# A change to a kernel

A Trainium2 kernel in Tile. Each change is traced through the code before it is run; then its result is given, and at the end why.

## The kernel

This version passes the check below. Parts that the changes do not touch are left out, as marked.

~~~python
import math
from contextlib import ExitStack
import concourse.bass as bass
import concourse.tile as tile
from concourse import mybir
from concourse.bass import ts
from concourse.masks import make_identity
from concourse._compat import with_exitstack
F32 = mybir.dt.float32
AF = mybir.ActivationFunctionType
ALU = mybir.AluOpType
AX = mybir.AxisListType
PSUM = bass.MemoryType.PSUM
DRAM = bass.MemoryType.DRAM
P = 128
LR = 0.001
EPS = 1e-5
TOP_K = 2
N_SHARED = 1
@with_exitstack
def kernel_body(
    ctx: ExitStack,
# ... lines 23 to 31 left out
    w_router_t: bass.AP,
    e_w1t: bass.AP,
    e_b1: bass.AP,
    e_w2t: bass.AP,
    e_b2: bass.AP,
    s_w1t: bass.AP,
# ... lines 38 to 43 left out
):
    nc = tc.nc
    B, S, D = x.shape
    NE = e_b2.shape[0]
    NFC = e_w1t.shape[2] // P
    NX = NE + 1
    NCH = S // P
    NT = B * NCH
    BLK = 4
    NBLK = NT // BLK
    BT = BLK * P
    NTOK = NT * P
    NTL = TOP_K * NTOK // P + NE - 1
    HW = D + 16
    WIN = 32
    ADV = 7
    AHD = ADV
    R = WIN * B
    Q = ADV * B
    C = R + AHD * B
    NR = S * B
    GL = 32
    TOL = 2.0 ** -15
    ALPHA = LR * 2.0 / (B * D)
    SCALE = 1.0 / math.sqrt(N_SHARED + TOP_K / NE)
    const = ctx.enter_context(tc.tile_pool(name="const", bufs=1))
    wpool = ctx.enter_context(tc.tile_pool(name="wpool", bufs=1))
    big = ctx.enter_context(tc.tile_pool(name="big", bufs=1))
    hpool = ctx.enter_context(tc.tile_pool(name="hpool", bufs=1))
    front = ExitStack()
    front.enter_context(tc.manual_schedule())
    ct_sb = const.tile([P, B], F32, name="ct_sb")
    nc.sync.dma_start(ct_sb, c_t)
    wmod_sb = const.tile([P, 6, D], F32, name="wmod_sb")
    nc.scalar.dma_start(wmod_sb, wmod.rearrange("p (m d) -> p m d", d=D))
    x_sb = big.tile([P, NT, D], F32, name="x_sb")
    half = NCH // BLK
    order = [b * half + i for i in range(half) for b in range(B)]
    def tok(ap, j):
        b, i = j // half, j % half
        return ap[b, i * BT:(i + 1) * BT, :].rearrange("(c p) d -> p c d", p=P)
    for j in order:
        nc.sync.dma_start(x_sb[:, ts(j, BLK), :], tok(x, j))
    wkv_sb = const.tile([P, 2 * D], F32, name="wkv_sb")
    nc.scalar.dma_start(wkv_sb, w_kv)
    wq_sb = const.tile([P, D], F32, name="wq_sb")
    nc.scalar.dma_start(wq_sb, w_q)
    a_bufs = [wpool.tile([P, D], F32, name=f"a{i}") for i in range(2)]
    c_bufs = [wpool.tile([P, D], F32, name=f"c{i}") for i in range(2)]
    u_bufs = [wpool.tile([P, D + 2], F32, name=f"u{i}") for i in range(2)]
    v_bufs = [wpool.tile([P, D + 1], F32, name=f"v{i}") for i in range(2)]
    def load_params(wa, wc, u, v, queue):
        queue.dma_start(wa, w1)
        queue.dma_start(u[:, D:D + 1], b1.rearrange("(p o) -> p o", o=1))
        queue.dma_start(wc, w2)
        queue.dma_start(v[:, 0:D], w2t)
        queue.dma_start(v[:, D:D + 1], b2.rearrange("(p o) -> p o", o=1))
    def half_bias(u):
        nc.vector.tensor_scalar(u[:, D + 1:D + 2], u[:, D:D + 1], 0.5, None, ALU.mult)
    def other(bufs, w):
        return bufs[0] if w is bufs[1] else bufs[1]
    load_params(a_bufs[0], c_bufs[0], u_bufs[0], v_bufs[0], nc.scalar)
    iw = const.tile([P, P + NE], F32, name="iw")
    ident, wr_sb = iw[:, 0:P], iw[:, P:P + NE]
    make_identity(nc, ident)
    halves = const.tile([P, 3], F32, name="halves")
# ... lines 110 to 112 left out
    ones = const.tile([P, P], F32, name="ones")
    nc.vector.memset(ones, 1.0)
    minus = const.tile([P, 1], F32, name="minus")
    nc.vector.memset(minus, -ALPHA)
    desc = const.tile([P, 1, NE], F32, name="desc")
    for e in range(NE):
        nc.vector.memset(desc[:, :, e:e + 1], float(NE - e))
    before = const.tile([P, WIN + ADV, B], F32, name="before")
    sw1 = const.tile([P, NFC * P], F32, name="sw1")
    sw2 = const.tile([P, NFC, D], F32, name="sw2")
    eb1 = const.tile([P, NX, NFC], F32, name="eb1")
    eb2 = const.tile([P, BLK, D], F32, name="eb2")
    I32 = mybir.dt.int32
    def iota(name, shape, pattern, base=0, mult=0):
        i = const.tile([P, *shape], I32, name=name + "_i")
        nc.gpsimd.iota(i, pattern=pattern, base=base, channel_multiplier=mult)
        f = const.tile([P, *shape], F32, name=name)
        nc.gpsimd.tensor_copy(f, i)
        return f
    tri = const.tile([P, P], F32, name="tri")
    ends = [const.tile([P, NE // 2 + NE], F32, name=f"ends{i}") for i in range(2)]
    eb1r = const.tile([P, P], F32, name="eb1r")
    wqT = const.tile([P, D], F32, name="wqT")
    ad_bufs = [const.tile([P, D + 1], F32, name=f"ad{i}") for i in range(2)]
    hm_bufs = [const.tile([P, R], F32, name=f"hm{i}") for i in range(2)]
    dl_bufs = [const.tile([P, D], F32, name=f"dl{i}") for i in range(2)]
    el_bufs = [const.tile([P, D], F32, name=f"el{i}") for i in range(2)]
    sums = const.tile([P, 3, 2, Q], F32, name="sums")
# ... lines 141 to 184 left out
    mod = const.tile([P, 6, B], F32, name="mod")
    gb_rep = const.tile([P, B, D], F32, name="gb_rep")
    mv = const.tile([P, NT], F32, name="mv")
    rstd = const.tile([P, NT], F32, name="rstd")
    def ln_stats(pool, j):
        st = pool.tile([P, BLK, 2, 3], F32, name="st")
# ... lines 191 to 195 left out
        both = pool.tile([P, BLK, 2], F32, name="both")
        half_ = pool.tile([P, BLK], F32, name="half_")
        var = pool.tile([P, BLK], F32, name="var")
# ... lines 199 to 205 left out
        g.tensor_tensor(
            rstd[:, c], var, halves[:, 2:3].to_broadcast([P, BLK]), ALU.pow
        )
    def ln_scaled(pool, j):
        xh = pool.tile([P, BLK, D], F32, name="xh")
        for i in range(BLK):
            c = j * BLK + i
            nc.vector.tensor_scalar(
                xh[:, i, :], x_sb[:, c, :], mv[:, c:c + 1], rstd[:, c:c + 1],
                ALU.subtract, ALU.mult,
            )
        return xh
    def ln_turned(pt, xh, j, shift, scale, dst):
        b = j // half
        for i in range(BLK):
            nc.tensor.transpose(pt[:, ts(i, P)], xh[:, i, :], ident)
        nc.scalar.activation(
            dst, pt, AF.Identity, bias=mod[:, shift, b:b + 1], scale=mod[:, scale, b:b + 1]
        )
    hT = hpool.tile([P, NBLK, BT], F32, name="hT")
    ffd = ctx.enter_context(tc.tile_pool(name="ffd", bufs=1, space=DRAM))
    h_sort = ffd.tile([NE * NTOK + P, HW], F32, name="h_sort")
    y_tab = ffd.tile([TOP_K * NTOK, D], F32, name="y_tab")
    e_all = ffd.tile([P, NE, 2 * NFC * P], F32, name="e_all")
    with tc.tile_pool(name="scanbig", bufs=1) as sbig, tc.tile_pool(
        name="kdram", bufs=1, space=DRAM
    ) as kdp, tc.tile_pool(name="s_sb", bufs=2) as sp_:
        kT = sbig.tile([P, S, B], F32, name="kT")
        vT = sbig.tile([P, S, B], F32, name="vT")
        k_dram = kdp.tile([(S + 2 * ADV) * B, D], F32, name="k_dram")
        k_tok = k_dram[0:S * B, :].rearrange("(s b) d -> b s d", b=B)
        g_dram = kdp.tile([NR, NR], F32, name="g_dram")
        kc = kT.rearrange("p s b -> p (s b)")
        vc = vT.rearrange("p s b -> p (s b)")
        PAIR = 2 * ADV - 1
        SHIFT = next(i for i in range(PAIR) if (S + WIN + i) % PAIR in (0, ADV - 1))
        def end(i):
            return (i + 1) * (ADV - 1) + (i + 1) // 2 - SHIFT
        def span(i):
            return min(max(0, end(i) - WIN), S), min(end(i), S)
        NI = next(i for i in range(S) if span(i)[0] == S)
        GI = next(i for i in range(NI) if span(i)[0])
        LG = NI - GI + 1
        PF = 6
        assert end(0) > 0 and span(NI - 1)[1] == S and end(NI) - WIN == S
        def group(g):
            o = span(GI + g - 1)[0]
            return o, span(GI + g)[0] - o
        def load_keys(c, queue):
            t, g0, g1 = k_rows[c % 2], c * GL, min((c + 1) * GL, LG)
# ... lines 256 to 267 left out
        def leaving(i):
            return k_rows[(i - GI) // GL % 2][:, (i - GI) % GL, :]
        def load_products(i, queue):
            (op, pe), (o, e) = span(i - 1), span(i)
            gm = sp_.tile([P, R], F32, name="gm", bufs=PF + 1)
            queue.dma_start(
                gm[0:(pe - op) * B, 0:(e - o) * B], g_dram[op * B:pe * B, o * B:e * B]
            )
            return gm
        k_rows = [sbig.tile([P, GL, D + 2], F32, name=f"k_row{i}") for i in range(2)]
        for i, eng in enumerate((nc.gpsimd, nc.vector)):
            eng.memset(k_rows[i], 0.0)
        FILL = 8
        blank = sbig.tile([P, FILL, HW], F32, name="blank")
        def fill(n):
            r0, r1 = n * P * FILL, min((n + 1) * P * FILL, NE * NTOK + P)
            nr = (r1 - r0) // P
            nc.sync.dma_start(
                h_sort[r0:r1, :].rearrange("(p r) d -> p r d", r=nr), blank[:, 0:nr, :]
            )
        def together(n):
            e, k = n // 2, n % 2
            nc.sync.dma_start(
                e_all[:, e, k * NFC * P:(k + 1) * NFC * P],
                e_w2t[:, e, :, :].rearrange("p c d -> p (c d)") if k else e_w1t[:, e, :],
            )
        early_work = [(together, n) for n in range(2 * NE)] + [
            (fill, n) for n in range(-(-(NE * NTOK + P) // (P * FILL)))
        ]
        ap_ = front.enter_context(tc.tile_pool(name="a_sb", bufs=2))
        aps = front.enter_context(tc.tile_pool(name="a_ps", bufs=2, space=PSUM))
        def bank(name, tag, shape, bufs=2):
            return aps.tile([P, *shape], F32, name=name, tag=tag, bufs=bufs)
        sc = ap_.tile([P, B], F32, name="sc", bufs=1)
        nc.scalar.activation(sc, minus.to_broadcast([P, B]), AF.Silu)
        nc.scalar.activation(sc, ct_sb, AF.Silu)
        for m0, m1 in ((0, 2), (2, 6)):
            pm = bank("pm", "r", [6, B])
            for m in range(m0, m1):
                nc.tensor.matmul(pm[:, m, :], lhsT=wmod_sb[:, m, :], rhs=sc, start=True, stop=True)
            if m0 == 0:
                ln_stats(ap_, order[0])
            else:
                ln_stats(ap_, order[1])
            nc.vector.tensor_copy(mod[:, m0:m1, :], pm[:, m0:m1, :])
            for m in (1, 4):
                if m0 <= m < m1:
                    nc.vector.tensor_scalar_add(mod[:, m, :], mod[:, m, :], 1.0)
        xhs = {}
        def project(j):
            b, s0 = j // half, (j % half) * BT
            for n in range(2):
                pk = bank("pk", "k", [BT], 4)
# ... lines 321 to 330 left out
            kr = ap_.tile([P, BLK, D], F32, name="kr")
            nc.vector.tensor_copy(kr, pr)
            nc.sync.dma_start(tok(k_tok, j), kr)
        GW = Q + R + P
        gw_bufs = [sp_.tile([P, P + GW], F32, name=f"gw{i}", bufs=1) for i in range(4)]
        flat = before.rearrange("p s b -> p (s b)")
        def multiply(r, pg):
            c0, c1 = r * P, min(r * P + GW, NR)
            nc.tensor.matmul(
                pg[:, 0:c1 - c0], lhsT=kc[:, c0:c0 + P], rhs=kc[:, c0:c1],
                start=True, stop=True,
            )
# ... lines 343 to 357 left out
        def gates():
            sgn = ap_.tile([P, 2, B], F32, name="sgn", bufs=1)
            mag = ap_.tile([P, 2, B], F32, name="mag", bufs=1)
            for i, m in enumerate((2, 5)):
                g, x_, y_ = mod[:, m, :], sgn[:, i, :], mag[:, i, :]
                nc.vector.tensor_scalar(x_, g, 0.0, 2.0, ALU.is_ge, ALU.mult)
                nc.vector.tensor_scalar(y_, g, -1.0, None, ALU.mult)
                nc.vector.tensor_tensor(y_, y_, g, ALU.max)
                nc.vector.tensor_scalar(
                    y_, y_, 0.25, SCALE if m == 5 else 1.0, ALU.max, ALU.mult
                )
                nc.vector.scalar_tensor_tensor(g, x_, -1.0, y_, ALU.add, ALU.mult)
        def gb_rows():
            pg = bank("pg", "t", [B, D])
            for b in range(B):
                dg = ap_.tile([P, P], F32, name="dg")
# ... lines 374 to 420 left out
        before = flat
# ... lines 422 to 424 left out
        with tc.tile_pool(name="s_ps", bufs=1, space=PSUM) as sps, tc.manual_schedule():
            def base(i, wa, alone):
                o, e = span(i)
                n = (min(e + AHD, S) - o) * B
                z = sps.tile([P, C + P], F32, name="z")
                nc.tensor.matmul(
                    z[:, 0:n], lhsT=wa, rhs=kc[:, o * B:o * B + n], start=True, stop=alone
                )
                return z
            def values(i, v):
                o, e = span(i)
                n = (e - o) * B
                vb = sp_.tile([P, R], F32, name="vb")
                nc.scalar.activation(
                    vb[:, 0:n], vc[:, o * B:o * B + n], AF.Identity, bias=v[:, D:D + 1],
                    scale=-1.0,
                )
                return vb
            def leave_u(i, dl):
                pu = sps.tile([P, 2 * D + 2], F32, name="pu")
                nc.tensor.matmul(
                    pu[:, 0:D + 2], lhsT=dl, rhs=leaving(i), start=True, stop=True
                )
                return pu
            def leave_v(ad, el):
                pv = sps.tile([P, 2 * D + 2], F32, name="pv")
                nc.tensor.matmul(pv[:, 0:D + 1], lhsT=el, rhs=ad, start=True, stop=True)
                return pv
            def update(bufs, w, p):
                new, n = other(bufs, w), w.shape[1]
                nc.vector.scalar_tensor_tensor(new, p[:, 0:n], -ALPHA, w, ALU.mult, ALU.add)
                return new
            def turn(p, w):
                nc.tensor.transpose(p[:, D + 2:2 * D + 2], w[:, 0:D], ident)
            def turned(bufs, w, p):
                new = other(bufs, w)
                nc.scalar.copy(new, p[:, D + 2:2 * D + 2])
                return new
            def add_changes(cur, old, n, m):
                sq = sp_.tile([P, 2, 2 * Q], F32, name="sq")
                va = sp_.tile([P, 2, Q], F32, name="va")
                ch = sp_.tile([P, 2, 2 * Q], F32, name="ch")
# ... lines 467 to 476 left out
            pt = sps.tile([P, 2 * D + 2], F32, name="pu")
# ... lines 478 to 483 left out
            for i in range(NI):
# ... lines 485 to 490 left out
                y = sps.tile([P, R + P], F32, name="y")
                da = sps.tile([P, D], F32, name="da")
                if prev:
                    ae_p, ad_p, er_p, dz_p, q_p = prev
                    nc.tensor.matmul(
                        z[:, 0:rn], lhsT=dz_p[0:ro, :], rhs=gms.pop(i)[0:ro, 0:rn],
                        start=False, stop=True,
                    )
                    nm = sp_.tile([P, R], F32, name="nm")
# ... lines 500 to 514 left out
                    )
                if i + PF < NI and i:
                    gms[i + PF] = load_products(i + PF, nc.sync)
                if early_work and i >= 9 and i % 3 == 0:
                    do, n = early_work.pop(0)
                    do(n)
                more = todo.pop(0) if todo else None
                if more is not None:
                    pk = sps.tile([P, GW], F32, name="pk")
# ... lines 524 to 528 left out
                ae = sp_.tile([P, 2, C], F32, name="ae", bufs=4)
                at, et = ae[:, 0, :], ae[:, 1, :]
                nc.scalar.activation(at[:, 0:rc], z[:, 0:rc], AF.Silu, bias=u[:, D:D + 1])
                th = sp_.tile([P, R], F32, name="th")
                nc.scalar.activation(
                    th[:, 0:rn], z[:, 0:rn], AF.Tanh, bias=u[:, D + 1:D + 2], scale=0.5
                )
                if more is not None:
                    masked(more, pk)
                mT = sp_.tile([P, R], F32, name="mT")
# ... lines 539 to 541 left out
                nc.tensor.matmul(
                    y[:, 0:rn], lhsT=wc, rhs=at[:, 0:rn], start=not prev, stop=True
                )
                ta = z[:, C:C + P]
# ... lines 546 to 548 left out
                if not last:
                    pg = sps.tile([P, 2, R], F32, name="pg")
# ... lines 551 to 557 left out
                tm = sps.tile([P, P], F32, name="tm")
# ... lines 559 to 568 left out
                dr = sp_.tile([P, D], F32, name="dr")
# ... lines 570 to 576 left out
                er = sp_.tile([P, D], F32, name="er")
                nc.scalar.copy(er[0:rn, :], y[0:rn, R:R + P])
                dz = sp_.tile([P, D], F32, name="dz")
# ... lines 580 to 588 left out
                if q:
                    turn(pv, v_new)
                    wc = turned(c_bufs, wc, pv)
                    u, v = u_new, v_new
                more = todo.pop(0) if todo else None
                if more is not None:
                    pk = sps.tile([P, GW], F32, name="pk")
                    multiply(more, pk)
                    masked(more, pk)
                if qn:
                    dl, el = dl_bufs[i % 2], el_bufs[i % 2]
                    nc.gpsimd.tensor_copy(dl[0:qn, :], dz[0:qn, :])
                    nc.gpsimd.tensor_copy(el[0:qn, :], er[0:qn, :])
                    if prev:
                        m = (span(i + 2)[0] - on) * B if i + 1 < NI else 0
                        add_changes(
                            ae[:, :, 0:qn + m], ae_p[:, :, q:q + qn + m], qn, m
                        )
                prev = (ae, ad, er, dz, q)
                c = (i - GI) // GL + 1
                if (i - GI) % GL == 1 and 1 < c and c * GL < LG:
                    load_keys(c, nc.sync)
            pu, pv = leave_u(NI, dl), leave_v(ad, el)
            u, v = update(u_bufs, u, pu), update(v_bufs, v, pv)
            turn(pu, u)
            turn(pv, v)
            wa, wc = turned(a_bufs, wa, pu), turned(c_bufs, wc, pv)
        assert not early_work
        flag = const.tile([1, 1], mybir.dt.int32, name="flag")
        with tc.tile_pool(name="f_sb", bufs=1) as fp, tc.tile_pool(
            name="f_ps", bufs=1, space=PSUM
        ) as fps:
            worst = fp.tile([P, 6], F32, name="worst")
            nc.vector.tensor_reduce(
                worst, sums.rearrange("p k v q -> p (k v) q"), AX.X, ALU.max
            )
            pf = fps.tile([1, 6, P], F32, name="pf")
            for k in range(6):
                nc.tensor.transpose(pf[:, k, :], worst[:, k:k + 1], ident)
            top = fp.tile([1, 6], F32, name="top")
            nc.vector.tensor_reduce(top, pf, AX.X, ALU.max)
            was, now, val = top[:, 2:4], top[:, 0:2], top[:, 4:6]
            ratio = fp.tile([1, 2], F32, name="ratio")
# ... lines 632 to 634 left out
            rest = fp.tile([1, 2], F32, name="rest")
            nc.vector.tensor_tensor(rest, now, ratio, ALU.mult)
            ok = fp.tile([1, 4], F32, name="ok")
# ... lines 638 to 643 left out
            nc.vector.tensor_scalar(flag, ok[:, 0:1], -1.0, 1.0, ALU.mult, ALU.add)
        again = nc.values_load(flag[0:1, 0:1], min_val=0, max_val=1)
        with tc.If(again > 0):
            load_params(wa, wc, u, v, nc.scalar)
            half_bias(u)
            with tc.tile_pool(name="o_sb", bufs=1) as op_, tc.tile_pool(
                name="o_ps", bufs=1, space=PSUM
            ) as ops:
                with tc.For_i(0, S, 1) as t:
                    kt = op_.tile([P, B], F32, name="kt")
                    nc.vector.tensor_copy(kt, kT[:, bass.ds(t, 1), :].rearrange("p s b -> p (s b)"))
                    vt = op_.tile([P, B], F32, name="vt")
                    nc.vector.tensor_copy(vt, vT[:, bass.ds(t, 1), :].rearrange("p s b -> p (s b)"))
                    pz = ops.tile([P, B], F32, name="pz1")
                    nc.tensor.matmul(pz, lhsT=wa, rhs=kt, start=True, stop=True)
                    a1 = op_.tile([P, B], F32, name="a1")
                    nc.scalar.activation(a1, pz, AF.Silu, bias=u[:, D:D + 1])
                    t1 = op_.tile([P, B], F32, name="t1")
                    nc.scalar.activation(t1, pz, AF.Tanh, bias=u[:, D + 1:D + 2], scale=0.5)
                    m1 = op_.tile([P, B], F32, name="m1")
                    nc.vector.scalar_tensor_tensor(m1, a1, 1.0, t1, ALU.subtract, ALU.mult)
                    d1 = op_.tile([P, B], F32, name="d1")
                    nc.vector.scalar_tensor_tensor(d1, a1, 1.0, m1, ALU.add, ALU.subtract)
                    py = ops.tile([P, B], F32, name="py1")
                    nc.tensor.matmul(py, lhsT=wc, rhs=a1, start=True, stop=True)
                    e1 = op_.tile([P, B], F32, name="e1")
# ... lines 670 to 672 left out
                    pt1 = ops.tile([B, 4, D], F32, name="pt1")
                    for k, src in enumerate((kt, a1, d1, e1)):
                        nc.tensor.transpose(pt1[:, k, :], src, ident)
                    r1 = op_.tile([B, 4, D + 1], F32, name="r1")
                    nc.vector.memset(r1, 1.0)
                    nc.vector.tensor_copy(r1[:, :, 0:D], pt1)
                    pd = ops.tile([B, D], F32, name="pd")
                    nc.tensor.matmul(pd, lhsT=e1, rhs=v[:, 0:D], start=True, stop=True)
                    z1 = op_.tile([B, D], F32, name="z1")
                    nc.vector.scalar_tensor_tensor(z1, pd, 0.5, r1[:, 2, 0:D], ALU.mult, ALU.mult)
                    pu1 = ops.tile([P, D + 2], F32, name="pu1")
# ... lines 684 to 687 left out
                    pv1 = ops.tile([P, 2 * D + 1], F32, name="pv1")
# ... lines 689 to 695 left out
                    for w, p in (
                        (wa, pu1[:, 0:D]), (u[:, D:D + 2], pu1[:, D:D + 2]),
                        (wc, pv1[:, 0:D]), (v, pv1[:, D:2 * D + 1]),
                    ):
                        nc.vector.scalar_tensor_tensor(w, p, -ALPHA, w, ALU.mult, ALU.add)
    ffn = ctx.enter_context(tc.tile_pool(name="ffn", bufs=1))
    with ExitStack() as stage, tc.tile_pool(
        name="e_pa", bufs=3, space=PSUM
    ) as pa, tc.tile_pool(name="e_py", bufs=2, space=PSUM) as epy, tc.tile_pool(
        name="e_pt", bufs=2, space=PSUM
    ) as ept, tc.tile_pool(name="e_pl", bufs=1, space=PSUM) as epl, tc.manual_schedule():
        def small(name, shape, dtype=F32):
            return ffn.tile([P, *shape], dtype, name=name)
        def bank(pool, name, tag, shape):
            return pool.tile([P, *shape], F32, name=name, tag=tag)
        def over_e(v_, n=BLK):
            return v_.unsqueeze(2).to_broadcast([P, n, NE])
        best = small("best", [TOP_K, NT])
        gate = small("gate", [TOP_K, NT])
        hs_all = [small(f"hs_all{j}", [NFC, BT]) for j in range(NBLK)]
        gT = small("gT", [NBLK, P])
        gpad = small("gpad", [NT, P // BLK])
        pl = small("pl", [NT, NE])
        taken = [small(f"taken{j}", [BLK, NE]) for j in range(NBLK)]
        carry = [small(f"carry{j}", [BLK, NE]) for j in range(NBLK + 1)]
        nc.vector.tensor_scalar(
            carry[0], region.unsqueeze(1).to_broadcast([P, BLK, NE]), 1.0 / P, None, ALU.mult
        )
        b2g = small("b2g", [B])
        nc.vector.tensor_tensor(
            b2g, v[:, D:D + 1].to_broadcast([P, B]), mod[:, 2, :], ALU.mult
        )
        pqw = bank(pa, "pqw", "a", [D])
        nc.tensor.matmul(pqw, lhsT=wqT, rhs=wa, start=True, stop=True)
        wqa = small("wqa", [D])
        nc.scalar.copy(wqa, pqw)
        nc.gpsimd.memset(gpad, 0.0)
        nc.gpsimd.memset(gpad[:, :, NE:NX], 1.0)
        qp = ExitStack()
        ep = qp.enter_context(tc.tile_pool(name="q_sb", bufs=2))
        HR = 5
        hrs = [ep.tile([P, BLK, TOP_K, HW], F32, name=f"hr{i}", bufs=1) for i in range(HR)]
        def ids(j, copy):
            copy(
                hrs[j % HR][:, :, :, D:HW],
                rowid[:, ts(j, BLK), :].unsqueeze(3).to_broadcast([P, BLK, TOP_K, HW - D]),
            )
        for j in range(HR):
            ids(j, nc.gpsimd.tensor_copy)
        aq, yq, pyts, mean, hits, ranks = {}, {}, {}, {}, {}, {}
        def mlp_a(j):
            pz = bank(pa, "pz", "a", [BT])
            nc.tensor.matmul(pz, lhsT=wqa, rhs=hT[:, j, :], start=True, stop=True)
            aq[j] = ep.tile([P, BT], F32, name="aq", bufs=6)
            nc.scalar.activation(aq[j], pz, AF.Silu, bias=u[:, D:D + 1])
        def mlp_b(j):
            b = j // half
            py = bank(epy, "pq", "y", [BT])
            nc.tensor.matmul(py, lhsT=wc, rhs=aq.pop(j), start=True, stop=True)
            yq[j] = ep.tile([P, BT], F32, name="yq")
            nc.scalar.activation(
                yq[j], py, AF.Identity, bias=b2g[:, b:b + 1], scale=mod[:, 2, b:b + 1]
            )
        def residual(j):
            pyts[j] = bank(ept, "pyt", "t", [BLK, D])
            y = yq.pop(j)
            for i in range(BLK):
                nc.tensor.transpose(pyts[j][:, i, :], y[:, ts(i, P)], ident)
        def added(j):
            xs = x_sb[:, ts(j, BLK), :]
            nc.vector.tensor_tensor(xs, pyts.pop(j), xs, ALU.add)
        def stats(j):
            st = ep.tile([P, BLK, 6], F32, name="st6")
            ag = ep.tile([P, BLK, 2], F32, name="ag")
            for i in range(BLK):
                nc.vector.bn_stats(st[:, i, :], x_sb[:, j * BLK + i, :])
            for i in range(BLK):
                nc.vector.bn_aggr(ag[:, i, :], st[:, i, :])
            var = ep.tile([P, BLK], F32, name="varq")
            nc.vector.tensor_scalar(var, ag[:, :, 1], EPS, None, ALU.add)
            r = [ep.tile([P, BLK], F32, name=f"r{i}") for i in range(2)]
            bits = ep.tile([P, BLK], I32, name="bits")
            nc.vector.tensor_single_scalar(bits, var.bitcast(I32), 1, ALU.arith_shift_right)
            nc.vector.tensor_scalar(
                r[0].bitcast(I32), bits, -1.0, float(0x5f3759df), ALU.mult, ALU.add
            )
            t = ep.tile([P, BLK], F32, name="tq")
            at = 0
            for _ in range(3):
                nc.vector.tensor_tensor(t, r[at], r[at], ALU.mult)
                nc.vector.scalar_tensor_tensor(t, t, -0.5, var, ALU.mult, ALU.mult)
                nc.vector.scalar_tensor_tensor(r[1 - at], t, 1.5, r[at], ALU.add, ALU.mult)
                at = 1 - at
            nm = ep.tile([P, BLK], F32, name="nmq")
            nc.vector.scalar_tensor_tensor(nm, ag[:, :, 0], -1.0, r[at], ALU.mult, ALU.mult)
            mean[j] = (nm, r[at])
        def turned_rows(j):
            nm, r = mean.pop(j)
            xh = ep.tile([P, BLK, D], F32, name="xh")
            for i in range(BLK):
                nc.scalar.activation(
                    xh[:, i, :], x_sb[:, j * BLK + i, :], AF.Identity, bias=nm[:, i:i + 1],
                    scale=r[:, i:i + 1],
                )
            ln_turned(bank(ept, "pt", "t", [BT]), xh, j, 3, 4, hT[:, j, :])
        def rows(j):
            if j >= HR:
                ids(j, nc.scalar.copy)
            ptrs = []
            for i in range(0, BLK, 2):
                ptr = bank(pa, "ptr", "a", [2, P + NE])
                for k in range(2):
                    nc.tensor.matmul(
                        ptr[:, k, :], lhsT=hT[:, j, ts(i + k, P)], rhs=iw,
                        start=True, stop=True,
                    )
                c = j * BLK + i
                nc.scalar.copy(pl[:, c:c + 2, :], ptr[:, :, P:P + NE])
                ptrs.append(ptr)
            for i in range(0, BLK, 2):
                nc.scalar.copy(
                    hrs[j % HR][:, i:i + 2, :, 0:D],
                    ptrs[i // 2][:, :, 0:P].unsqueeze(2).to_broadcast([P, 2, TOP_K, D]),
                )
        def choose(j):
            c = ts(j, BLK)
            hits[j] = ep.tile([P, TOP_K, BLK, NE], F32, name="hits")
            rest = pl[:, c, :]
            first = ep.tile([P, BLK], F32, name="first")
            for k in range(TOP_K):
# ... lines 826 to 831 left out
                if k + 1 < TOP_K:
                    left = ep.tile([P, BLK, NE], F32, name="left")
# ... lines 834 to 840 left out
        def rank(j):
            rk = bank(epl, "rk", "l", [BLK, NE])
            nc.tensor.matmul(rk, lhsT=tri, rhs=taken[j], start=True, stop=False)
            for d in range(1, BLK):
                nc.tensor.matmul(
                    rk[:, d:BLK, :], lhsT=ones, rhs=taken[j][:, 0:BLK - d, :],
                    start=False, stop=False,
                )
            nc.tensor.matmul(rk, lhsT=ones, rhs=carry[j], start=False, stop=True)
            ranks[j] = rk
        def count(j):
            own = ep.tile([P, NE], F32, name="own")
            nc.vector.tensor_reduce(
                own, taken[j].rearrange("p c e -> p e c"), AX.X, ALU.add
            )
            nc.vector.tensor_tensor(
                carry[j + 1], carry[j], own.unsqueeze(1).to_broadcast([P, BLK, NE]), ALU.add
            )
        def send(j):
            at = ep.tile([P, TOP_K, BLK, NE], F32, name="at")
# ... lines 861 to 864 left out
            place = ep.tile([P, TOP_K, BLK], F32, name="place")
            nc.vector.tensor_reduce(place, at, AX.X, ALU.add)
            place_i = ep.tile([P, TOP_K, BLK], I32, name="place_i", bufs=HR)
            nc.vector.tensor_copy(place_i, place)
            for i in range(BLK):
                for k in range(TOP_K):
                    w = nc.gpsimd.indirect_dma_start(
                        out=h_sort[:, :], out_offset=bass.IndirectOffsetOnAxis(
                            ap=place_i[:, k, i:i + 1], axis=0
                        ),
                        in_=hrs[j % HR][:, i, k, :], in_offset=None,
                        bounds_check=NE * NTOK - 1, oob_is_err=False,
                    )
                    tc.declare_no_dep(w.ins, group="places", reason="places are disjoint")
                    tc.add_to_no_dep_group("places", w.ins)
        ups = [(j, f) for j in range(NBLK) for f in range(NFC)]
        def shared_up(n):
            for _ in range(n):
                if ups:
                    j, f = ups.pop(0)
                    ph = bank(pa, "ph", "a", [BT])
                    nc.tensor.matmul(
                        ph, lhsT=sw1[:, ts(f, P)], rhs=hT[:, j, :], start=True, stop=True
                    )
                    nc.scalar.activation(
                        hs_all[j][:, f, :], ph, AF.Gelu_apprx_tanh, bias=eb1[:, NE, f:f + 1]
                    )
        for j in range(4):
            mlp_a(j)
            if j == 1:
                mlp_b(0)
            if j == 2:
                residual(0)
                added(0)
                mlp_b(1)
        stats(0)
        residual(1)
        added(1)
        turned_rows(0)
        mlp_b(2)
        rows(0)
        stats(1)
        residual(2)
        for j in range(4, NBLK):
            mlp_a(j)
        for j in range(NBLK):
            choose(j)
# ... lines 912 to 914 left out
            if j + 3 < NBLK:
                mlp_b(j + 3)
            if j >= 1:
                shared_up(2)
            if j + 1 < NBLK:
                rows(j + 1)
            if j + 2 < NBLK:
                added(j + 2)
            send(j)
            count(j)
            if j + 2 < NBLK:
                stats(j + 2)
            if j + 3 < NBLK:
                residual(j + 3)
            if j >= 1:
                shared_up(3)
        prob, two, sm = small("prob", [NT, NE]), small("two", [NT]), small("sm", [NT])
        nc.vector.tensor_tensor(prob, pl, over_e(best[:, 0, :], NT), ALU.subtract)
        nc.vector.tensor_tensor(two, best[:, 1, :], best[:, 0, :], ALU.subtract)
        nc.scalar.activation(prob, prob, AF.Exp)
        nc.scalar.activation(two, two, AF.Exp)
        pp = bank(epl, "pp", "l", [NE])
        nc.tensor.matmul(pp, lhsT=ones, rhs=carry[NBLK][:, 0, :], start=True, stop=True)
        cnt = small("cnt", [NE])
        nc.vector.tensor_tensor(cnt, pp, region, ALU.subtract)
        over = small("over", [NE, NT])
        nc.vector.tensor_tensor(
            over, cnt.unsqueeze(2).to_broadcast([P, NE, NT]),
            edge.unsqueeze(1).to_broadcast([P, NE, NT]), ALU.is_gt,
        )
        tiles = small("tiles", [NE])
        nc.vector.tensor_reduce(tiles, over, AX.X, ALU.add)
        nc.vector.tensor_reduce(sm, prob, AX.X, ALU.add)
        nc.vector.reciprocal(gate[:, 0, :], sm)
        nc.vector.tensor_tensor(prob, prob, over_e(gate[:, 0, :], NT), ALU.mult)
        for j in range(NBLK):
            nc.vector.tensor_tensor(
                gpad[:, ts(j, BLK), 0:NE], prob[:, ts(j, BLK), :], taken[j], ALU.mult
            )
        nc.vector.tensor_tensor(gate[:, 1, :], two, gate[:, 0, :], ALU.mult)
        for h in range(2):
            pg = bank(ept, "pg", "t", [NBLK // 2, P])
            for i in range(NBLK // 2):
                j = h * (NBLK // 2) + i
                nc.tensor.transpose(
                    pg[:, i, :], gpad[:, ts(j, BLK), :].rearrange("p c e -> p (c e)"), ident
                )
            nc.scalar.copy(gT[:, h * (NBLK // 2):(h + 1) * (NBLK // 2), :], pg)
        h0 = NE // 2
        nc.vector.tensor_copy(ends[0][:, h0:h0 + NE], tiles)
        at, d = 0, 1
# ... lines 966 to 985 left out
        nc.vector.scalar_tensor_tensor(
            head, gone, float(NTOK // P), head, ALU.mult, ALU.add
        )
        which = small("which", [NTL, 2], I32)
        nc.vector.tensor_scalar(
            which[:, :, 1], head, float(P), float(NE * NTOK), ALU.mult, ALU.min
        )
        whose = small("whose", [NTL])
        nc.vector.tensor_scalar(whose, gone, float(NE - 1), None, ALU.min)
        nc.vector.tensor_copy(which[:, :, 0], whose)
        code = small("code", [NTL, NFC])
        nc.vector.scalar_tensor_tensor(
            code, whose.unsqueeze(2).to_broadcast([P, NTL, NFC]), float(NFC),
            lane[:, 0:NFC].unsqueeze(1).to_broadcast([P, NTL, NFC]), ALU.mult, ALU.add,
        )
        nc.vector.tensor_scalar(code, code, part, None, ALU.is_equal)
        pb = bank(epl, "pb", "l", [NTL, NFC])
        nc.tensor.matmul(
            pb.rearrange("p t f -> p (t f)"), lhsT=eb1r,
            rhs=code.rearrange("p t f -> p (t f)"), start=True, stop=True,
        )
        b1t = small("b1t", [NTL, NFC])
        nc.vector.tensor_copy(b1t, pb)
        qp.close()
        ep = stage.enter_context(tc.tile_pool(name="e_sb", bufs=2))
        def shared_down(c):
            j, i = c // BLK, c % BLK
            py = bank(epy, "ps", "y", [D])
            nc.tensor.matmul(py, lhsT=gT[:, j, :], rhs=eb2[:, i, :], start=True, stop=False)
            for f in range(NFC):
                nc.tensor.matmul(
                    py, lhsT=hs_all[j][:, f, ts(i, P)], rhs=sw2[:, f, :],
                    start=False, stop=(f == NFC - 1),
                )
            sh = ep.tile([P, D], F32, name="sh")
            nc.vector.tensor_tensor(sh, py, gb_rep[:, j // half, :], ALU.mult)
            nc.vector.tensor_tensor(x_sb[:, c, :], x_sb[:, c, :], sh, ALU.add)
        def values(t):
            return [
                nc.sync.value_load(which[0:1, t, i:i + 1], min_val=0, max_val=m)
                for i, m in enumerate((NE - 1, NE * NTOK))
            ]
        def weights(e):
            wt = ep.tile([P, 2, NFC, P], F32, name="wt", bufs=5)
            nc.sync.dma_start(
                wt.rearrange("p k f d -> p (k f d)"),
                e_all[:, bass.ds(e, 1), :].rearrange("p e f -> p (e f)"),
            )
            return wt
        def tokens(at):
            xg = ep.tile([P, HW], F32, name="xg", bufs=6)
            nc.sync.dma_start(xg, h_sort[bass.ds(at, P), :])
            return xg
        def turn_in(xg):
            pt = bank(ept, "pt2", "t", [P])
            nc.tensor.transpose(pt, xg[:, 0:D], ident)
            xT = ep.tile([P, P], F32, name="xT", bufs=3)
            nc.vector.tensor_copy(xT, pt)
            to = ep.tile([P, 1], I32, name="to", bufs=6)
            nc.vector.tensor_copy(to, xg[:, D:D + 1])
            return xT, to
        def up(t, xT, wt):
            ph = bank(pa, "ph2", "a", [NFC, P])
            hs = ep.tile([P, NFC, P], F32, name="hs2", bufs=3)
            for f in range(NFC):
                nc.tensor.matmul(
                    ph[:, f, :], lhsT=wt[:, 0, f, :], rhs=xT, start=True, stop=True
                )
            for f in range(NFC):
                nc.scalar.activation(
                    hs[:, f, :], ph[:, f, :], AF.Gelu_apprx_tanh, bias=b1t[:, t, f:f + 1]
                )
            return hs
        def down(hs, wt, to):
            py = bank(epy, "py2", "y", [P])
            for f in range(NFC):
                nc.tensor.matmul(
                    py, lhsT=hs[:, f, :], rhs=wt[:, 1, f, :], start=(f == 0), stop=(f == NFC - 1)
                )
            yg = ep.tile([P, P], F32, name="yg2", bufs=4)
            nc.vector.tensor_copy(yg, py)
            w = nc.gpsimd.indirect_dma_start(
                out=y_tab[:, :], out_offset=bass.IndirectOffsetOnAxis(ap=to, axis=0),
                in_=yg[:], in_offset=None, bounds_check=TOP_K * NTOK - 1, oob_is_err=False,
            )
            tc.declare_no_dep(w.ins, group="rows", reason="rows of tiles are disjoint")
            tc.add_to_no_dep_group("rows", w.ins)
        AHEAD = 4
        LATE = 16
        vals = [values(t) for t in range(AHEAD)]
        ws = {t: weights(vals[t][0]) for t in range(AHEAD)}
        xs = {t: tokens(vals[t][1]) for t in range(AHEAD)}
        for c in range(NT - LATE):
            shared_down(c)
        downs = list(range(NT - LATE, NT))
        cur = turn_in(xs.pop(0))
        prev = None
        for t in range(NTL):
            if t + AHEAD < NTL:
                e, at = values(t + AHEAD)
                ws[t + AHEAD] = weights(e)
                xs[t + AHEAD] = tokens(at)
            nxt = turn_in(xs.pop(t + 1)) if t + 1 < NTL else None
            hs = up(t, cur[0], ws[t])
            if downs and (t + 1) * LATE // NTL > LATE - len(downs):
                shared_down(downs.pop(0))
            if prev:
                down(*prev)
            prev = (hs, ws.pop(t), cur[1])
            cur = nxt
        down(*prev)
        assert not ups and not downs
        yts = []
        for j in range(NBLK):
            yt = hs_all[j][:, 0:2, :].rearrange("p f (c d) -> p (f c) d", d=TOP_K * D)
            (nc.scalar if j % 2 else nc.sync).dma_start(
                yt,
                y_tab[j * BT * TOP_K:(j + 1) * BT * TOP_K, :].rearrange(
                    "(c p k) d -> p c (k d)", p=P, k=TOP_K
                ),
            )
            yts.append(yt)
        for j in range(NBLK):
            b, yt = j // half, yts[j]
            o = ep.tile([P, BLK, D], F32, name="o", bufs=3)
            for i in range(BLK):
# ... lines 1112 to 1122 left out
def kernel(**inputs):
# ... lines 1124 to 1152 left out
    for name, a in laid.items():
        a = np.ascontiguousarray(a)
        arrays[f"in_{name}_dram"] = a
        args.append(
            nc.dram_tensor(
# ... lines 1158 to 1160 left out
    shape = inputs["L0_attn_x"].shape
    args.append(nc.dram_tensor("out_0_dram", shape, F32, kind="ExternalOutput").ap())
# ... lines 1163 to 1167 left out
~~~

## The check

Each version is built for the chip and then run in the instruction-level simulator with its race detector on. The run must end, and the outputs must be finite and agree with the reference within bounds. A version can fail by a data race, a semaphore race, a deadlock, NaN or inf, wrong values, a read of memory that it has not written, or a refusal by the build. The simulator fills memory that was never written with NaN and refuses most reads of bytes that still belong to an earlier tile. Tile gives a tile its slot at its first write; tiles of one tag take their slots in the order in which the code first writes them, while other ready work may be reordered; a deadlock over slots is found when the kernel is built. The race detector takes semaphore waits and drains, with what follows from them, as order. Queue order serves between TensorE's matmuls and transposes, except in the row-tile case below; on another engine it does not order a compute instruction's write after an earlier compute instruction's read, whatever the distance. It also counts as data races, when nothing orders them, two engines on one PSUM bank and 32-partition quadrant, reads included; two matmuls from different row tiles of one tiling mode into one bank and quadrant; and two Pool instructions in which different Q7 cores both read or both write the same 16 partitions, the cores being counted from each operand's start partition. A wait on an engine's compute instruction covers its earlier compute instructions. Most reads of SBUF or PSUM bytes last written under another tensor's name are refused, padding included.

## Change 1, to the kernel above

~~~diff
--- before.py
+++ after.py
@@ -54,7 +54,7 @@
     BT = BLK * P
     NTOK = NT * P
     NTL = TOP_K * NTOK // P + NE - 1
-    HW = D + 16
+    HW = D + 8
     WIN = 32
     ADV = 7
     AHD = ADV
@@ -223,10 +223,13 @@
             dst, pt, AF.Identity, bias=mod[:, shift, b:b + 1], scale=mod[:, scale, b:b + 1]
         )
     hT = hpool.tile([P, NBLK, BT], F32, name="hT")
+    wqa = hpool.tile([P, D], F32, name="wqa")
+    b2g = hpool.tile([P, B], F32, name="b2g")
+    aq = {j: hpool.tile([P, BT], F32, name=f"aq{j}") for j in range(2)}
+    yq = {0: hpool.tile([P, BT], F32, name="yq0")}
     ffd = ctx.enter_context(tc.tile_pool(name="ffd", bufs=1, space=DRAM))
     h_sort = ffd.tile([NE * NTOK + P, HW], F32, name="h_sort")
     y_tab = ffd.tile([TOP_K * NTOK, D], F32, name="y_tab")
-    e_all = ffd.tile([P, NE, 2 * NFC * P], F32, name="e_all")
     with tc.tile_pool(name="scanbig", bufs=1) as sbig, tc.tile_pool(
         name="kdram", bufs=1, space=DRAM
     ) as kdp, tc.tile_pool(name="s_sb", bufs=2) as sp_:
@@ -285,15 +288,7 @@
             nc.sync.dma_start(
                 h_sort[r0:r1, :].rearrange("(p r) d -> p r d", r=nr), blank[:, 0:nr, :]
             )
-        def together(n):
-            e, k = n // 2, n % 2
-            nc.sync.dma_start(
-                e_all[:, e, k * NFC * P:(k + 1) * NFC * P],
-                e_w2t[:, e, :, :].rearrange("p c d -> p (c d)") if k else e_w1t[:, e, :],
-            )
-        early_work = [(together, n) for n in range(2 * NE)] + [
-            (fill, n) for n in range(-(-(NE * NTOK + P) // (P * FILL)))
-        ]
+        blanks = list(range(-(-(NE * NTOK + P) // (P * FILL))))
         ap_ = front.enter_context(tc.tile_pool(name="a_sb", bufs=2))
         aps = front.enter_context(tc.tile_pool(name="a_ps", bufs=2, space=PSUM))
         def bank(name, tag, shape, bufs=2):
@@ -515,9 +510,8 @@
                     )
                 if i + PF < NI and i:
                     gms[i + PF] = load_products(i + PF, nc.sync)
-                if early_work and i >= 9 and i % 3 == 0:
-                    do, n = early_work.pop(0)
-                    do(n)
+                if blanks and i >= 9 and i % 4 == 1:
+                    fill(blanks.pop(0))
                 more = todo.pop(0) if todo else None
                 if more is not None:
                     pk = sps.tile([P, GW], F32, name="pk")
@@ -613,11 +607,32 @@
             turn(pu, u)
             turn(pv, v)
             wa, wc = turned(a_bufs, wa, pu), turned(c_bufs, wc, pv)
-        assert not early_work
+        assert not blanks
         flag = const.tile([1, 1], mybir.dt.int32, name="flag")
+        def query(pz, a, j):
+            nc.tensor.matmul(pz, lhsT=wqa, rhs=hT[:, j, :], start=True, stop=True)
+            nc.scalar.activation(a, pz, AF.Silu, bias=u[:, D:D + 1])
+        def answer(py, y, a, j):
+            b = j // half
+            nc.tensor.matmul(py, lhsT=wc, rhs=a, start=True, stop=True)
+            nc.scalar.activation(
+                y, py, AF.Identity, bias=b2g[:, b:b + 1], scale=mod[:, 2, b:b + 1]
+            )
+        def queries(pool):
+            def bank1(shape):
+                return pool.tile([P, *shape], F32, name="qs", tag="qs", bufs=2)
+            pqw = bank1([D])
+            nc.tensor.matmul(pqw, lhsT=wqT, rhs=wa, start=True, stop=True)
+            nc.scalar.copy(wqa, pqw)
+            nc.gpsimd.tensor_tensor(
+                b2g, v[:, D:D + 1].to_broadcast([P, B]), mod[:, 2, :], ALU.mult
+            )
+            for j in range(2):
+                query(bank1([BT]), aq[j], j)
+            answer(bank1([BT]), yq[0], aq[0], 0)
         with tc.tile_pool(name="f_sb", bufs=1) as fp, tc.tile_pool(
             name="f_ps", bufs=1, space=PSUM
-        ) as fps:
+        ) as fps, tc.manual_schedule():
             worst = fp.tile([P, 6], F32, name="worst")
             nc.vector.tensor_reduce(
                 worst, sums.rearrange("p k v q -> p (k v) q"), AX.X, ALU.max
@@ -625,6 +640,7 @@
             pf = fps.tile([1, 6, P], F32, name="pf")
             for k in range(6):
                 nc.tensor.transpose(pf[:, k, :], worst[:, k:k + 1], ident)
+            queries(fps)
             top = fp.tile([1, 6], F32, name="top")
             nc.vector.tensor_reduce(top, pf, AX.X, ALU.max)
             was, now, val = top[:, 2:4], top[:, 0:2], top[:, 4:6]
@@ -698,6 +714,7 @@
                         (wc, pv1[:, 0:D]), (v, pv1[:, D:2 * D + 1]),
                     ):
                         nc.vector.scalar_tensor_tensor(w, p, -ALPHA, w, ALU.mult, ALU.add)
+                queries(ops)
     ffn = ctx.enter_context(tc.tile_pool(name="ffn", bufs=1))
     with ExitStack() as stage, tc.tile_pool(
         name="e_pa", bufs=3, space=PSUM
@@ -721,20 +738,15 @@
         nc.vector.tensor_scalar(
             carry[0], region.unsqueeze(1).to_broadcast([P, BLK, NE]), 1.0 / P, None, ALU.mult
         )
-        b2g = small("b2g", [B])
-        nc.vector.tensor_tensor(
-            b2g, v[:, D:D + 1].to_broadcast([P, B]), mod[:, 2, :], ALU.mult
-        )
-        pqw = bank(pa, "pqw", "a", [D])
-        nc.tensor.matmul(pqw, lhsT=wqT, rhs=wa, start=True, stop=True)
-        wqa = small("wqa", [D])
-        nc.scalar.copy(wqa, pqw)
+        w2_all = small("w2_all", [NE, NFC, D])
+        nc.sync.dma_start(w2_all, e_w2t)
         nc.gpsimd.memset(gpad, 0.0)
         nc.gpsimd.memset(gpad[:, :, NE:NX], 1.0)
         qp = ExitStack()
         ep = qp.enter_context(tc.tile_pool(name="q_sb", bufs=2))
+        hp = qp.enter_context(tc.tile_pool(name="h_sb", bufs=1))
         HR = 5
-        hrs = [ep.tile([P, BLK, TOP_K, HW], F32, name=f"hr{i}", bufs=1) for i in range(HR)]
+        hrs = [hp.tile([P, BLK, TOP_K, HW], F32, name=f"hr{i}") for i in range(HR)]
         def ids(j, copy):
             copy(
                 hrs[j % HR][:, :, :, D:HW],
@@ -742,20 +754,13 @@
             )
         for j in range(HR):
             ids(j, nc.gpsimd.tensor_copy)
-        aq, yq, pyts, mean, hits, ranks = {}, {}, {}, {}, {}, {}
+        pyts, mean, hits, ranks = {}, {}, {}, {}
         def mlp_a(j):
-            pz = bank(pa, "pz", "a", [BT])
-            nc.tensor.matmul(pz, lhsT=wqa, rhs=hT[:, j, :], start=True, stop=True)
-            aq[j] = ep.tile([P, BT], F32, name="aq", bufs=6)
-            nc.scalar.activation(aq[j], pz, AF.Silu, bias=u[:, D:D + 1])
+            aq[j] = ep.tile([P, BT], F32, name="aq", bufs=5)
+            query(bank(pa, "pz", "a", [BT]), aq[j], j)
         def mlp_b(j):
-            b = j // half
-            py = bank(epy, "pq", "y", [BT])
-            nc.tensor.matmul(py, lhsT=wc, rhs=aq.pop(j), start=True, stop=True)
             yq[j] = ep.tile([P, BT], F32, name="yq")
-            nc.scalar.activation(
-                yq[j], py, AF.Identity, bias=b2g[:, b:b + 1], scale=mod[:, 2, b:b + 1]
-            )
+            answer(bank(epy, "pq", "y", [BT]), yq[j], aq.pop(j), j)
         def residual(j):
             pyts[j] = bank(ept, "pyt", "t", [BLK, D])
             y = yq.pop(j)
@@ -889,17 +894,14 @@
                     nc.scalar.activation(
                         hs_all[j][:, f, :], ph, AF.Gelu_apprx_tanh, bias=eb1[:, NE, f:f + 1]
                     )
-        for j in range(4):
-            mlp_a(j)
-            if j == 1:
-                mlp_b(0)
-            if j == 2:
-                residual(0)
-                added(0)
-                mlp_b(1)
+        residual(0)
+        added(0)
+        mlp_b(1)
+        mlp_a(2)
         stats(0)
         residual(1)
         added(1)
+        mlp_a(3)
         turned_rows(0)
         mlp_b(2)
         rows(0)
@@ -927,7 +929,7 @@
             if j + 3 < NBLK:
                 residual(j + 3)
             if j >= 1:
-                shared_up(3)
+                shared_up(2)
         prob, two, sm = small("prob", [NT, NE]), small("two", [NT]), small("sm", [NT])
         nc.vector.tensor_tensor(prob, pl, over_e(best[:, 0, :], NT), ALU.subtract)
         nc.vector.tensor_tensor(two, best[:, 1, :], best[:, 0, :], ALU.subtract)
@@ -937,6 +939,7 @@
         nc.tensor.matmul(pp, lhsT=ones, rhs=carry[NBLK][:, 0, :], start=True, stop=True)
         cnt = small("cnt", [NE])
         nc.vector.tensor_tensor(cnt, pp, region, ALU.subtract)
+        shared_up(2)
         over = small("over", [NE, NT])
         nc.vector.tensor_tensor(
             over, cnt.unsqueeze(2).to_broadcast([P, NE, NT]),
@@ -1006,7 +1009,9 @@
         )
         b1t = small("b1t", [NTL, NFC])
         nc.vector.tensor_copy(b1t, pb)
+        shared_up(len(ups))
         qp.close()
+        wp = stage.enter_context(tc.tile_pool(name="w_sb", bufs=2))
         ep = stage.enter_context(tc.tile_pool(name="e_sb", bufs=2))
         def shared_down(c):
             j, i = c // BLK, c % BLK
@@ -1017,7 +1022,7 @@
                     py, lhsT=hs_all[j][:, f, ts(i, P)], rhs=sw2[:, f, :],
                     start=False, stop=(f == NFC - 1),
                 )
-            sh = ep.tile([P, D], F32, name="sh")
+            sh = wp.tile([P, D], F32, name="sh")
             nc.vector.tensor_tensor(sh, py, gb_rep[:, j // half, :], ALU.mult)
             nc.vector.tensor_tensor(x_sb[:, c, :], x_sb[:, c, :], sh, ALU.add)
         def values(t):
@@ -1026,12 +1031,9 @@
                 for i, m in enumerate((NE - 1, NE * NTOK))
             ]
         def weights(e):
-            wt = ep.tile([P, 2, NFC, P], F32, name="wt", bufs=5)
-            nc.sync.dma_start(
-                wt.rearrange("p k f d -> p (k f d)"),
-                e_all[:, bass.ds(e, 1), :].rearrange("p e f -> p (e f)"),
-            )
-            return wt
+            w1t = wp.tile([P, NFC * P], F32, name="w1t", bufs=5)
+            nc.sync.dma_start(w1t, e_w1t[:, bass.ds(e, 1), :].rearrange("p e f -> p (e f)"))
+            return w1t
         def tokens(at):
             xg = ep.tile([P, HW], F32, name="xg", bufs=6)
             nc.sync.dma_start(xg, h_sort[bass.ds(at, P), :])
@@ -1044,23 +1046,26 @@
             to = ep.tile([P, 1], I32, name="to", bufs=6)
             nc.vector.tensor_copy(to, xg[:, D:D + 1])
             return xT, to
-        def up(t, xT, wt):
+        def up(t, xT, w1t):
             ph = bank(pa, "ph2", "a", [NFC, P])
             hs = ep.tile([P, NFC, P], F32, name="hs2", bufs=3)
             for f in range(NFC):
                 nc.tensor.matmul(
-                    ph[:, f, :], lhsT=wt[:, 0, f, :], rhs=xT, start=True, stop=True
+                    ph[:, f, :], lhsT=w1t[:, ts(f, P)], rhs=xT, start=True, stop=True
                 )
             for f in range(NFC):
                 nc.scalar.activation(
                     hs[:, f, :], ph[:, f, :], AF.Gelu_apprx_tanh, bias=b1t[:, t, f:f + 1]
                 )
             return hs
-        def down(hs, wt, to):
+        def down(t, hs, to):
+            e = nc.tensor.value_load(which[0:1, t, 0:1], min_val=0, max_val=NE - 1)
             py = bank(epy, "py2", "y", [P])
             for f in range(NFC):
                 nc.tensor.matmul(
-                    py, lhsT=hs[:, f, :], rhs=wt[:, 1, f, :], start=(f == 0), stop=(f == NFC - 1)
+                    py, lhsT=hs[:, f, :],
+                    rhs=w2_all[:, bass.ds(e, 1), f, :].rearrange("p e d -> p (e d)"),
+                    start=(f == 0), stop=(f == NFC - 1),
                 )
             yg = ep.tile([P, P], F32, name="yg2", bufs=4)
             nc.vector.tensor_copy(yg, py)
@@ -1071,7 +1076,7 @@
             tc.declare_no_dep(w.ins, group="rows", reason="rows of tiles are disjoint")
             tc.add_to_no_dep_group("rows", w.ins)
         AHEAD = 4
-        LATE = 16
+        LATE = 20
         vals = [values(t) for t in range(AHEAD)]
         ws = {t: weights(vals[t][0]) for t in range(AHEAD)}
         xs = {t: tokens(vals[t][1]) for t in range(AHEAD)}
@@ -1086,12 +1091,12 @@
                 ws[t + AHEAD] = weights(e)
                 xs[t + AHEAD] = tokens(at)
             nxt = turn_in(xs.pop(t + 1)) if t + 1 < NTL else None
-            hs = up(t, cur[0], ws[t])
+            hs = up(t, cur[0], ws.pop(t))
             if downs and (t + 1) * LATE // NTL > LATE - len(downs):
                 shared_down(downs.pop(0))
             if prev:
                 down(*prev)
-            prev = (hs, ws.pop(t), cur[1])
+            prev = (t, hs, cur[1])
             cur = nxt
         down(*prev)
         assert not ups and not downs
~~~

### Trace

1. The diff, in order.
 - `HW` goes from D+16 to D+8, which sets the row width of `h_sort`, `blank`, `hrs` and `xg`.
 - `hpool` gains `wqa`, `b2g`, `aq0`, `aq1` and `yq0`. DRAM `e_all` goes.
 - `early_work` becomes `blanks`, filled on `i % 4 == 1`.
 - `query`, `answer` and `queries` are new, with PSUM tag `qs`, bufs=2, called in `fps` (now manual) and at the end of the `If`.
 - `w2_all` enters `ffn` by one sync DMA. `hrs` move to pool `h_sb`.
 - `aq` takes 5 slots. The prologue and the `shared_up` calls are reordered.
 - Pool `w_sb` takes `sh` and `w1t`. `down` loads e on the tensor engine and slices `w2_all`.
 - `LATE` becomes 20.

2. Sizes. D = P = 128. The old `aq` (bufs=6) held blocks 3 to NBLK-1 at once, which fits NBLK = 8, so NT = 32. R = WIN·B must fit 128 partitions, so take B = 4, S = 1024. The old `shared_up` gave 7·5 = 35 pops before `assert not ups`, which fits NFC = 4 (32 pairs). These sizes are inferred.

3. Do the blanks all get written? PAIR = 13 and 1056 mod 13 = 3, so SHIFT = 3. end(NI) = 1056 requires 6n + n//2 = 1059, so n = 163 and NI = 162. Old count: i = 9..159 by 3 gives 51 chances for 2·NE plus the fills; NE = 8 gives 16 + 33 = 49, NE = 9 gives 55, so NE = 8 fits. New count: i = 9, 13, ..., 161 gives 39 chances for 33 fills. The first has r0 = 0, nr = 8; the last has r0 = 32768, r1 = 32896, nr = 1. `assert not blanks` holds.

4. Does the narrower row lose a field? `ids` writes D:HW, eight copies of the row id, and `turn_in` reads only column D. The `hrs` row, the `h_sort` row and the `xg` row are all 136 words. `blank` has the same width; its fill values lie in unseen lines. No printed index reaches past D+8.

5. PSUM in `fps`: `pf` is 6·128·4 = 3072 B, two banks, and `qs` takes two, so four. In `ops`: `pz1`, `py1`, `pt1` (2048 B), `pd`, `pu1` (520 B) and `pv1` (1028 B) take one each, six, plus two for `qs`: eight of eight. The total fits exactly on the printed tiles.

6. `qs` slots: `pqw` in slot 0, read by `nc.scalar.copy(wqa, pqw)`; query 0 in slot 1, read by Silu; query 1 in slot 0 after that copy; answer in slot 1 after Silu 0. Each reader stands before the next writer of its slot in the code, so no cycle over slots arises. `pf` is in other banks, so the vector reduction of `pf` shares no bank with these matmuls.

7. Who writes the inputs of `queries`? `wa`, `wc`, `u` and `v` are final after the last `turned` lines. `wqT` and `mod` are const tiles made in front, and `hT` blocks were read by the same query before turned rows were written. `b2g` is now made by `nc.gpsimd.tensor_tensor` from SBUF operands only, which GpSimd may read. All five outputs are written before the `If` whichever way it goes.

8. Does the fallback leave stale results? `load_params` resets the weights, `For_i` updates them in place, then `queries(ops)` stands after the loop and inside the pools and rewrites `wqa`, `b2g`, both `aq` and `yq[0]`. The names `wa`, `wc`, `u`, `v` are the same tiles, so both paths agree.

9. Prologue keys. `residual(0)` pops yq 0. `mlp_b(1)` pops aq 1, made in `queries`. `mlp_a(2)` and `mlp_a(3)` come before `mlp_b(2)` and the loop's `mlp_b(3)`. Slots of tag `aq`: 2, 3, 4, 5, 6, then 7 reuses the slot of 2, whose read in `mlp_b(2)` precedes `mlp_a(7)`. Five suffice. `turned_rows(0)` overwrites hT block 0 after query 0; Tile's dependency tracking orders the write after that read.

10. Shared expert: j = 1..7 gives 7·4 = 28, then 2, then `shared_up(len(ups))` takes 2, total 32, before any `shared_down`. LATE = 20: NTL = 64 + 7 = 71. Twelve go first. (t+1)·20//71 rises by at most one per trip and equals 20 at t = 70, so the twentieth pops on the last trip and `assert not ups and not downs` holds.

11. New weights path. `w2_all` is [P, 8, 4, 128], the layout by which the old code indexed `e_w2t[:, e, :, :]`. It is written by one DMA before any `down`. `w2_all[:, bass.ds(e, 1), f, :]` is [P, 1, 128], flattened to [P, 128], a unit-step moving operand in SBUF. The step stays in the free dimension, so the partition rule of the Trainium skill's SBUF page is met. e comes from `which[0:1, t, 0:1]`, as before, and t travels in `prev`, so `hs` and the expert match. Trip 0: `up(0)`, no `down`; trip 1: `down(0, ...)`; the end: `down(70, ...)`. The Trainium skill does not say how many registers TensorE has; each loaded value lives for one `down`.

12. `w1t`, bufs=5: AHEAD = 4 plus the current one; `ws.pop(t)` is read by `up` only. `w1t[:, ts(f, P)]` matches the old first half. Later `ep` and `wp` lie over closed pools, and Tile makes their first writes wait for the releases.

13. SBUF in the query stage, bytes per partition.
 - const, printed: about 21664. `x_sb` 16384. wpool 4224.
 - hpool: 16384 + 512 + 32 + 4096 + 2048 = 23072.
 - ffn: `hs_all` 65536, `w2_all` 16384, `gT` and `gpad` 8192, the rest about 9800, so about 99936.
 - Query pools: `hrs` 5·4352 = 21760, `aq` 10240, `yq` 4096, `xh` 4096, small tiles about 2300, so about 42500.
 - Sum: about 207800 against about 208 KiB.
 
 About 5200 B remain for constants and small tiles in unseen lines: iota pairs and a possible [NTL, NE] tile of 2272 B. The total cannot be closed. The cuts of `HW` (1280 B) and of `aq` (2048 B) go the right way.

14. Late stage: `w1t` 10240, `hs2` 6144, `o` 6144, `xg` 6·544 and small ones come to about 30 KiB, below the query pools. That stage does not bind.

15. Weighing. No race, stale read or slot cycle was found. The riskiest new access is the register-sliced `w2_all` read in `down`, closed by the single earlier DMA and by the bounds 0..NE-1. The remaining danger is a build refusal for space in the query stage, which the printed lines leave narrowly fitting. The forecast is a pass, with refusal as the alternative.

Verdict before the run: it passes the check (chance of passing: 71 in 100).

### Result

The version passed the check. It also gave the right result on a Trainium2 chip.

## Why change 1 passed

A near version deadlocked:

~~~text
DeadlockException: Deadlock detected!
Tile aq_10464 (needed by I-10467, InstActivation from kernel.py::614) is waiting for a slot of tag 'aq' (without tag= or offset=, a tile's tag is its name) of pool 'q_sb' (bufs=4); all of that tag's slots are held by aq_10389, aq_10452, aq_10456, aq_10460.
If the tiles on a line above must be live at the same time, raise bufs= for their tag or give some of them another tag.
  line 1168, in kernel: with tile.TileContext(nc) as tc:
~~~

From that version to this one:

~~~diff
--- before.py
+++ after.py
@@ -55,5 +55,5 @@
     NTOK = NT * P
     NTL = TOP_K * NTOK // P + NE - 1
-    HW = D + 16
+    HW = D + 8
     WIN = 32
     ADV = 7
@@ -757,5 +757,5 @@
         pyts, mean, hits, ranks = {}, {}, {}, {}
         def mlp_a(j):
-            aq[j] = ep.tile([P, BT], F32, name="aq", bufs=4)
+            aq[j] = ep.tile([P, BT], F32, name="aq", bufs=5)
             query(bank(pa, "pz", "a", [BT]), aq[j], j)
         def mlp_b(j):
~~~

The tag that could most easily have broken is `aq` in pool `q_sb`. With eight blocks, a count that step 2 infers from the old `bufs=6` and the `shared_up` calls, `mlp_a(2)` and `mlp_a(3)` come first. `mlp_b(2)` reads tile 2, and `for j in range(4, NBLK)` then makes tiles 4 to 7. Tile 3 is read only by `mlp_b(j + 3)` in the later loop at j = 0. So tiles 3, 4, 5, 6 and 7 are live together. With `bufs=5`, tile 7 takes the slot of tile 2, whose reader stands earlier in the code.

With `bufs=4`, tile 6 takes the slot of tile 2, and tile 7 needs that of tile 3. The message fits: `aq_10464` waits while `aq_10389`, `aq_10452`, `aq_10456` and `aq_10460` hold all slots. The last three and the waiting one are evenly spaced, as four calls of one loop would be. They are likely blocks 4 to 7, and the far earlier `aq_10389` is block 3. The waiting activation in `query` stands before the `mlp_b(3)` that would free the slot, and the stage is under `tc.manual_schedule()`.

The deciding rule, from the message and the check's slot rule, is that a tag needs as many slots as it has tiles live at once in code order, where a manual schedule keeps the read that would free a slot behind the waiting write. The kernel before the change had `bufs=6` for the same five.

The trace in hindsight. The forecast was right. Step 9 decided it: "Slots of tag `aq`: 2, 3, 4, 5, 6, then 7 reuses the slot of 2", and the near version's message bears out that count. The result settles step 13's doubt, about 5200 B left beside unseen const and small tiles: the build found room. It also settles step 11's doubt about TensorE registers, since the version built and ran right on the chip. The sizes in step 2 were inferred, not printed. Step 4 left the fill of `blank` to unseen lines. Step 15 named the `w2_all` read as the riskiest access, while the near version failed at `aq`, a tag with no slot to spare.

To carry over. When a change lowers `bufs` for a tag or moves part of its producers elsewhere under a manual schedule, list each tile's first write and last read in code order and count the tiles live at the last producer before the next reader. The slots must be at least that count where the read that would free one is held behind the waiting write.
